# A change to a kernel

A Trainium2 kernel in raw Bass. Each change is traced through the code before it is run; then its result is given, and at the end why.

## The inputs

The reference program's inputs, by name, type and shape:

~~~text
L0_attn_x: float32 [2, 1024, 512]
L0_attn_w_qkv: float32 [768, 512]
L0_attn_b_qkv: float32 [768]
L0_attn_w_o: float32 [512, 512]
L0_attn_b_o: float32 [512]
L0_ffn_W: float32 [512, 512]
L0_ffn_lora_A: float32 [32, 512]
L0_ffn_lora_B: float32 [512, 32]
L0_ffn_magnitude: float32 [512]
L1_attn_w_qkv: float32 [768, 512]
L1_attn_b_qkv: float32 [768]
L1_attn_w_o: float32 [512, 256]
L1_attn_b_o: float32 [512]
L1_ffn_W_base: float32 [512, 512]
L1_ffn_b_base: float32 [512]
L1_ffn_W_router: float32 [8, 512]
L1_ffn_lora_A: float32 [8, 16, 512]
L1_ffn_lora_B: float32 [8, 512, 16]
~~~

## The kernel

This version passes the check below. Parts that the changes do not touch are left out, as marked.

~~~python
import itertools
from contextlib import ExitStack
import numpy as np
import concourse.bass as bass
from concourse import mybir
F32 = mybir.dt.float32
F32R = mybir.dt.float32r
BF16 = mybir.dt.bfloat16
U32 = mybir.dt.uint32
ALU = mybir.AluOpType
ACT = mybir.ActivationFunctionType
AX = mybir.AxisListType
P = 128
BATCH, SEQ, D = 2, 1024, 512
NT = SEQ // P
KC = D // P
HALF = 512
EPS = 1e-5
EXPERTS, RANK = 8, 16
ER = EXPERTS * RANK
NEG = -1e30
MOE_COLS = ER + EXPERTS + D
MOE_HALF = MOE_COLS // 2
BASE_FIRST = MOE_HALF - ER - EXPERTS
SHIFT_DELAY = 3
class Attention:
    def __init__(self, name, q_heads, kv_heads, dim, scale, row_tiles, rope, ahead, slack):
        self.name, self.dim, self.scale, self.rope = name, dim, scale, rope
# ... lines 29 to 99 left out
    def plan_products(self):
        first, second = [("v", t) for t in range(4)], [("v", t) for t in range(4, NT)]
# ... lines 102 to 107 left out
        self.begun = {k: sum(sum(n) for m, n in self.ring_in.items() if m <= k) for k in self.ring_in}
# ... lines 109 to 130 left out
    def plan_ring(self):
# ... lines 132 to 157 left out
        for s in range(total + self.lag + 4):
            for slot in range(self.slots):
                dst = self.ring_at[s][slot]
# ... lines 161 to 167 left out
                if slot == 0:
                    for c in range(2):
                        e = s - self.lag - 2 - self.last_step[c]
                        if e >= 0 and e % ns == 0 and e // ns < self.units:
                            dst.append(("norm", e // ns, c))
        self.ring = self.ring_first + [x for step in self.ring_at for slot in step for x in slot]
        self.ring_len = len(self.ring)
        self.norm_at = [i for i, item in enumerate(self.ring) if item[0] == "norm"]
A0 = Attention("rot", 32, 8, 16, 0.25, 2, True, ahead=1.07, slack=12)
A1 = Attention("std", 8, 8, 32, 1.0, 1, False, ahead=1.07, slack=12)
# ... lines 178 to 184 stand in the diff
WO_ATT = {WO0: A0, WO1: A1}
ATT_OF_CHAIN = {0: QKV0, 1: QKV1}
HOME = {FFN_A: "E", QKV0: "O", WO0: "O", FFN_B: "E", MOE_A: "X", QKV1: "O", WO1: "E", MOE_B: "O"}
STAT_SLOTS = 8
XN_SLOTS = 6
# ... lines 190 to 196 left out
        st, a = chain[-1], ATT[chain[-1]]
# ... lines 198 to 205 left out
TURNS = [it for ticks in TICKS for k in ticks for it in k.turns]
TURN_NO = {it: n for n, it in enumerate(TURNS)}
LN_NO = {it: n for n, it in enumerate([it for it in TURNS if it[0] in LN_RANK])}
# ... lines 209 to 213 left out
        self.sem = ctx.enter_context(nc.semaphore(name))
        self.per_seq = per_seq
    def at(self, b, n):
        return b * self.per_seq + n
def build(nc, x_in, W, scratch, k_rows, q_rows, k1_rows, q1_rows, out):
    ctx = ExitStack()
    with ctx:
        def sb(name, shape, dt=F32):
            return ctx.enter_context(nc.sbuf_tensor(name, shape, dt))
        def signal(name, per_seq):
            return Signal(nc, ctx, name, per_seq)
# ... lines 225 to 227 left out
        x = sb("x", [P, NT, D])
        features = sb("features", [P, KC * SEQ])
        xT = sb("xT", [P, 2, 2, KC, P], F32R)
        ops = sb("ops", [P, 20, SEQ], F32R)
        v_mem = sb("v_mem", [P, NT * 8 * 33])
        probs = sb("probs", [P, 6, 2, HALF])
        w_odd = sb("w_odd", [P, 2, KC * 768], F32R)
        wlora = sb("wlora", [P, D])
        bias_qk0 = sb("bias_qk0", [P, 5])
# ... lines 237 to 244 stand in the diff
        expert_no = sb("expert_no", [P, EXPERTS])
        minus_half = sb("minus_half", [P, 1])
        stats = sb("stats", [P, 2, 6])
        mv = sb("mv", [P, STAT_SLOTS, 2])
        var_eps = sb("var_eps", [P, STAT_SLOTS, 1])
        minus_mean = sb("minus_mean", [P, STAT_SLOTS, 1])
        rstd = sb("rstd", [P, STAT_SLOTS, 1])
        ln_bias = sb("ln_bias", [P, STAT_SLOTS, 1])
        top = sb("top", [P, 8])
        top_at = sb("top_at", [P, 8], U32)
# ... lines 255 to 266 left out
        at = [0]
# ... lines 268 to 276 left out
        ones = features[:, 2600:2728]
# ... lines 278 to 286 left out
        def weights(st, part):
            n = ATT[st].feats if st in ATT else MOE_COLS if st in MOE_RANK else D
            kc = 2 if st == WO1 else KC
            return regions[HOME[st]][part][:, 0:kc * n].rearrange("p (k n) -> p k n", k=kc)
        xT_group = {st: [ops_flat[:, n:n + 4096].rearrange("p (m k s) -> p m k s", m=2, k=KC) for n in first]
                    for st, first in ((QKV0, (4096, 12288)), (QKV1, (0, 8192)))}
        def rope_set(n):
            prods = features[:, 2048 * n:2048 * (n + 1)].rearrange("p (n s) -> p n s", n=4)
            hi, lo = (ops_flat[:, 2048 * n + 1024 * i:2048 * n + 1024 * (i + 1)].rearrange("p (m s) -> p m s", m=2)
# ... lines 296 to 299 left out
        def queries(a, u):
            first = 10240 + 2048 * (u % 3) if a is A0 else 4096 + 2048 * u
            return ops_flat[:, first:first + 2048].rearrange("p (c i s) -> p c i s", c=2, i=2)
        def keys(a, u, i):
            first = 16384 + 1024 * (u // 2) if a is A0 else 12288 + 1024 * (2 * u + i)
# ... lines 305 to 310 left out
        bank = ctx.enter_context(nc.psum_tensor("bank", [P, 8, 512], F32))
        turn = [bank[:, 0, :], bank[:, 1, :]]
        prod = [bank[:, 2:4, :], bank[:, 4:6, :]]
# ... lines 314 to 319 left out
        s_const = signal("const_ready", 0)
        s_pool = signal("pool_memsets", 0)
        gate_sum = signal("gate_sum", 2 * NT)
        staged = {n: ctx.enter_context(nc.semaphore(f"staged_{n}")) for n in ("ones", "wqkv0", "wo0", "base", "wqkv1", "wo1")}
        s_w = ctx.enter_context(nc.semaphore("biases_loaded"))
        s_qkv_bias = ctx.enter_context(nc.semaphore("qkv_biases_loaded"))
# ... lines 326 to 332 stand in the diff
        keys_second_done = signal("second_keys_loaded", 32)
        queries_first = signal("first_queries_loaded", 32)
        queries_in = [signal(f"queries_loaded{n}", (160, 192, 128)[n]) for n in range(3)]
# ... lines 336 to 340 left out
        chunks_of = [2 if st == WO1 else KC for st in range(8)]
        w_hi_ready = signal("w_hi_ready", sum(chunks_of))
# ... lines 343 to 354 left out
        xn_ready = signal("xn_ready", 6 * NT)
        turned = signal("turned", 8 * NT)
        xT_hi_ready = signal("xT_hi_ready", 8 * NT)
# ... lines 358 to 364 stand in the diff
        route_exp = signal("route_exp", 2 * NT * 2)
        route_sum = signal("route_sum", 2 * NT)
        route_inv = signal("route_inv", 2 * NT)
        route_second = signal("route_second", 2 * NT)
        base_added = signal("base_added", 2 * NT)
# ... lines 370 to 373 left out
        for st, a in ATT.items():
# ... lines 375 to 383 left out
            s["ones"] = signal(f"{n}_ones_loaded", 16 * a.row_tiles)
# ... lines 385 to 404 left out
        def rope_sums(eng, ops_of, b, n):
# ... lines 406 to 410 left out
            ops_of.tensor_tensor(prods[0:m, 1, :], prods[0:m, 1, :], prods[0:m, 2, :], ALU.add).then_inc(s["turned"].sem, 1)
# ... lines 412 to 419 left out
        def _(sp):
            sp.dma_start(dora_a, W["ffn_a"]).then_inc(s_ffn_in, 16)
            sp.dma_start(dora_b, W["ffn_b"]).then_inc(s_ffn_in, 16)
            sp.dma_start(eff, W["ffn_w"].rearrange("(k p) n -> p k n", p=P)).then_inc(s_ffn_in, 16)
            sp.dma_start(magnitude, W["mag"].partition_broadcast(P)).then_inc(s_ffn_in, 16)
# ... lines 425 to 428 left out
            def store_x(b):
                for t in range(NT):
                    sp.wait_ge(x_new.sem, x_new.at(b, UPD_RANK[MOE_B] * NT + t + 1))
                    sp.dma_start(out[b, t * P:(t + 1) * P, :], x[:, t, :]).then_inc(x_stored[t].sem, 16)
            def load_tables(b):
                sp.dma_start(cos_t, W["rope_cos"]).then_inc(tables_loaded.sem, 16)
                sp.dma_start(sin_t, W["rope_sin"]).then_inc(tables_loaded.sem, 16)
            def load_ones(st):
                a = ATT[st]
                sp.wait_ge(staged["ones"], 16)
                for r in range(a.row_tiles):
# ... lines 440 to 447 stand in the diff
                                 (bias_v[QKV1], W["bias_v1"].partition_broadcast(P))):
                    sp.dma_start(dst[:, :], src).then_inc(s_qkv_bias, 16)
            def load_weights(b, st):
                name = {QKV0: "wqkv0", QKV1: "wqkv1", WO0: "wo0", WO1: "wo1", MOE_A: "base", MOE_B: "base"}.get(st, "dora")
                if name in staged:
                    sp.wait_ge(staged[name], 16)
                sp.dma_start(weights(st, 1).bitcast(F32), scratch[name].rearrange("(k p) n -> p k n", p=P)
# ... lines 455 to 470 left out
            def store_rope(b, n):
                s, g, keys_only = qs[QKV0], 1 if n in (2, 3, 5) else 0, n in (0, 2)
                _, hi, lo = rope_set(n % 2)
                lanes, rows = (64, k_rows) if keys_only else (P, q_rows[16 * (n // 4):16 * (n // 4) + 16])
                rows = rows.rearrange("h (p m d) s -> p m h d s", p=3, m=2)
                sp.wait_ge(s["hi"].sem, s["hi"].at(b, n + 1))
# ... lines 477 to 480 left out
                sp.wait_ge(s["lo"].sem, s["lo"].at(b, n + 1))
# ... lines 482 to 484 left out
            def load_keys(b, g):
                sp.wait_ge(rope_stored[2 * g].sem, rope_stored[2 * g].at(b, 96))
                for r in range(2):
                    dst = all_keys(A0)[64 * r:64 * r + A0.part_rows, :].bitcast(F32).rearrange("p (n s) -> p n s", n=4)
# ... lines 489 to 521 left out
            def standard_operands(b):
                a, s = A1, qs[QKV1]
                for n, (j, g) in enumerate(blocks1):
                    rows = (k1_rows if j % 2 else q1_rows)[4 * (j // 2):4 * (j // 2) + 4].rearrange(
                        "h (p d) s -> p h d s", p=3)[:, :, :, HALF * g:HALF * (g + 1)]
                    hi, lo = (m.bitcast(F32) for m in high_low(n))
                    sp.wait_ge(s["hi"].sem, s["hi"].at(b, n + 1))
                    sp.dma_start(rows[0], hi).then_inc(block_stored[n].sem, 16)
                    sp.dma_start(rows[1 if j % 2 else 2], hi).then_inc(block_stored[n].sem, 16)
                    sp.wait_ge(s["read"].sem, s["read"].at(b, a.product_no("qk", j, g) + 1))
                    sp.dma_start(rows[2 if j % 2 else 1], lo).then_inc(block_stored[n].sem, 16)
# ... lines 533 to 535 left out
            def load_standard(b, n):
# ... lines 537 to 539 left out
                if j % 2:
                    first = 12288 + 4096 * (j // 2)
                    dst = ops_flat[0:A1.part_rows, first:first + 4096].bitcast(F32).rearrange("p (h s) -> p h s", h=4)
# ... lines 543 to 553 left out
            def stage(name):
                sp.dma_start(scratch[name], W[name]).then_inc(staged[name], 16)
# ... lines 556 to 558 left out
            sp.wait_ge(s_eff["ready"], KC)
            sp.dma_start(scratch["dora"].rearrange("(k p) n -> p k n", p=P), eff).then_inc(s_scratch, 16)
            sp.wait_ge(s_scratch, 16)
            for b in range(BATCH):
                after(b - 1, MOE_B)
# ... lines 564 to 567 left out
                    load_biases()
                rotated_operands(b)
                after(b, QKV0)
                for u in (1, 2):
# ... lines 572 to 577 stand in the diff
                load_ones(QKV1)
                standard_operands(b)
                after(b, QKV1)
                load_weights(b, WO1)
                load_weights(b, MOE_B)
                standard_attention(b)
                if b + 1 < BATCH:
                    after(b, WO1)
# ... lines 586 to 588 left out
                    load_x(b + 1)
            for t in range(NT):
                sp.wait_ge(x_stored[t].sem, x_stored[t].at(BATCH, 0))
        @block.tensor
# ... lines 593 to 599 stand in the diff
            for k in range(KC):
                pe.wait_ge(s_eff["sq"], k + 1)
                last = mm(bank[:, 4, :], ones, dora_sq[:, k, :], start=(k == 0), stop=(k == KC - 1))
            last.then_inc(s_eff["norm"], 1)
            def turn_x(b, st, t):
                n = TURN_NO[st, t]
                if st in WO_ATT:
                    if t == 0:
                        normed(QKV0 if st == WO0 else QKV1, b, pe)
                    src = features[:, t * D:(t + 1) * D]
                    kc = KC if st == WO0 else 2
                else:
                    l = LN_NO[st, t]
                    pe.wait_ge(xn_ready.sem, xn_ready.at(b, l + 1))
                    src, kc = xn[l % XN_SLOTS], KC
                wait(pe, xT_ready, b, n - 1)
                for k in range(kc):
                    last = nc.tensor.transpose(turn[n % 2][:, k * P:(k + 1) * P], src[:, k * P:(k + 1) * P], identf[:])
                last.then_inc(turned.sem, 1)
            def begin(b, st, t):
                n = product_no(st, t)
# ... lines 621 to 631 stand in the diff
                        between()
                return last
            def heads_product(b, st, kind, j, g=0, between=None):
                a, s = ATT[st], qs[st]
                m = a.product_no(kind, j, g) if kind == "qk" else a.product_no(kind, j)
                dst = qkv_banks[m % 3]
# ... lines 638 to 640 left out
                elif m < 3:
                    pe.wait_ge(x_new.sem, x_new.at(b, product_no(FFN_A if st == QKV0 else MOE_A, 7)))
                else:
                    pe.wait_ge(s["read"].sem, s["read"].at(b, m - 2))
                hi, lo = weights(st, 0), weights(st, 1)
                if kind == "qk":
                    x_hi, x_lo = xT_group[st][g][:, 0, :, :], xT_group[st][g][:, 1, :, :]
                    cols = slice(j * P, (j + 1) * P)
                    for k in range(KC):
                        mm(dst, hi[:, k, cols], x_hi[:, k, :], start=(k == 0), stop=False)
                        mm(dst, lo[:, k, cols], x_hi[:, k, :], start=False, stop=False)
                        last = mm(dst, hi[:, k, cols], x_lo[:, k, :], start=False, stop=(k == KC - 1))
                        if between is not None:
                            between()
                else:
                    tokens, n = slice(j % 4 * P, (j % 4 + 1) * P), a.kv_feats
                    x_hi, x_lo = xT_group[st][j // 4][:, 0, :, tokens], xT_group[st][j // 4][:, 1, :, tokens]
                    if a.rope:
# ... lines 659 to 664 left out
                        last = mm(wide, x_hi[:, KC - 1, :], both[:, :, KC - 1, :], start=False, stop=True)
                    else:
                        for k in range(KC):
                            mm(dst[:, 0:n], x_hi[:, k, :], hi[:, k, a.qk_feats:], start=(k == 0), stop=False)
                            mm(dst[:, 0:n], x_hi[:, k, :], lo[:, k, a.qk_feats:], start=False, stop=False)
                            last = mm(dst[:, 0:n], x_lo[:, k, :], hi[:, k, a.qk_feats:], start=False, stop=(k == KC - 1))
                last.then_inc(s["product"].sem, 1)
            def product(b, st, t):
                n = begin(b, st, t)
                if t == 0:
                    pe.wait_ge(w_ready.sem, w_ready.at(b, chunks_before(st + 1)))
                three_passes(prod[n % 2][:, 0, :], n, weights(st, 0), weights(st, 1)).then_inc(prod_ready.sem, 1)
            def expert_half(b, st, t, first, between=None):
                n = begin(b, st, t) if first else product_no(st, t)
# ... lines 679 to 686 stand in the diff
                r = MOE_RANK[st] * NT + t
                pe.wait_ge(hw_ready.sem, hw_ready.at(b, r + 1))
                nc.tensor.transpose(hw_turns[r % 2], hw[r % 2], identf[:]).then_inc(hw_turned.sem, 1)
            def lora(b, st, t):
                n, r = product_no(st, t), MOE_RANK[st] * NT + t
                pe.wait_ge(hwT_ready.sem, hwT_ready.at(b, r + 1))
                mm(prod[n % 2][:, 1, MOE_HALF:MOE_HALF + BASE_FIRST], hwT[r % 2], wlora[:, 0:BASE_FIRST], start=True, stop=True)
                mm(prod[n % 2][:, 0, 0:MOE_HALF], hwT[r % 2], wlora[:, BASE_FIRST:], start=False, stop=True
                   ).then_inc(prod_ready.sem, 1)
            def ring_item(b, st, i):
                a, s = ATT[st], qs[st]
                kind, u, n = a.ring[i]
                dst = ring[i % 3]
                if i >= 3:
                    ring_free(b, st, i)
                elif i == 0:
                    pe.wait_ge(x_new.sem, x_new.at(b, product_no(FFN_A if st == QKV0 else MOE_A, NT)))
                if kind == "max":
                    t, kp, w, heads_in, diag = a.max_banks[n]
                    operands_ready(b, st, u, t)
                    for h, (r, hi) in enumerate(heads_in):
                        rows = a.score_rows(r, a.part_rows)
                        last = mm(dst[:, h * w:(h + 1) * w], queries(a, u)[rows, t // 4, hi, t % 4 * P:(t % 4 + 1) * P],
                                  keys(a, u, hi)[rows, HALF * kp:HALF * kp + w], start=True, stop=True)
                elif kind == "shift":
                    m = 8 * a.unit_heads
                    pe.wait_ge(s["shift"].sem, s["shift"].at(b, 2 * u + n + 1))
                    last = nc.tensor.transpose(dst[0:m, 0:P], shifts[:, n, 0:m].bitcast(F32), identf[:])
                else:
                    c = 2 * u + n
                    pe.wait_ge(s["raw"].sem, s["raw"].at(b, c + 1))
                    for j in range(4):
                        last = nc.tensor.transpose(dst[:, j * P:(j + 1) * P],
                                                   heads_raw[:, c % 2, j * P:(j + 1) * P], identf[:])
                last.then_inc(s["ring_full"].sem, 1)
# ... lines 722 to 776 left out
            def attention(b, st):
# ... lines 778 to 785 left out
                def score(g, n):
# ... lines 787 to 794 left out
                    heads_of, cols = a.events[k_][n]
                    block, columns = slice(j * P, (j + 1) * P), slice(q0 - HALF * c, q0 - HALF * c + w)
                    if a.row_tiles == 1:
                        for i in heads_of:
                            rows = a.score_rows(0, a.part_rows + 2)
                            last = mm(scores[:, 2 * (e % 2) + i, 0:w], keys(a, u, i)[rows, block],
                                      queries(a, u)[rows, c, i, columns], start=True, stop=True)
                    else:
                        for r in range(2):
                            rows = a.score_rows(r, a.part_rows + 2)
                            dst = scores[:, 2 * (e % 2) + r, 0:cols].rearrange("p (i q) -> p i q", q=w)
                            last = mm(dst, keys(a, u, 0)[rows, block],
                                      queries(a, u)[rows, c, heads_of[0]:heads_of[-1] + 1, columns], start=True, stop=True)
                    last.then_inc(s["scored"].sem, 1)
                def value(g):
# ... lines 810 to 817 left out
                    for h, (r, i) in enumerate(a.heads):
                        e, n, first = a.probs_at(u, k_, r, i)
                        last = mm(heads[a.head_rows * h:a.head_rows * h + a.dim + 1, q0 - HALF * c:HALF],
                                  v[:, j, a.kv_head(u, r, i), :], probs[:, e % 6, n, first:first + w],
                                  start=(j == 0), stop=(j == 4 * c + 3))
                    last.then_inc(s["pv"].sem, 1)
                ring_items(len(a.ring_first) - count["ring"])
                pe.wait_ge(s["ones"].sem, s["ones"].at(b, 16 * a.row_tiles))
# ... lines 826 to 837 left out
            for b in range(BATCH):
                chain(b, 0)
                attention(b, QKV0)
                pe.wait_ge(s_w, 16 * 4)
# ... lines 842 to 845 left out
        def _(dve):
            V = nc.vector
            def statistics(b, st, t):
# ... lines 849 to 854 left out
                else:
                    dve.wait_ge(x_new.sem, x_new.at(b, (LN_RANK[st] - 1) * NT + t + 1))
# ... lines 857 to 860 left out
                V.tensor_scalar(var_eps[:, n % STAT_SLOTS, :], mv[:, n % STAT_SLOTS, 1:2], EPS, None, ALU.add
                                ).then_inc(ln_eps.sem, 1)
                V.tensor_scalar(minus_mean[:, n % STAT_SLOTS, :], mv[:, n % STAT_SLOTS, 0:1], -1.0, None, ALU.mult
                                ).then_inc(ln_minus.sem, 1)
            def turned_lo(b, st, t):
                n = TURN_NO[st, t]
                kc = chunks_of[st]
                dve.wait_ge(xT_hi_ready.sem, xT_hi_ready.at(b, n + 1))
                V.tensor_tensor(turned_into(st, t, 1), turn[n % 2][:, 0:kc * P].rearrange("p (k c) -> p k c", k=kc),
                                turned_into(st, t, 0).bitcast(F32), ALU.subtract).then_inc(xT_ready.sem, 1)
# ... lines 871 to 888 stand in the diff
                n, r = product_no(st, t), MOE_RANK[st] * NT + t
                logits = prod[n % 2][:, 1, ER:ER + EXPERTS]
                dve.wait_ge(hl_ready.sem, hl_ready.at(b, r + 1))
# ... lines 892 to 898 stand in the diff
                n, r = product_no(st, t), MOE_RANK[st] * NT + t
                dve.wait_ge(route_exp.sem, route_exp.at(b, 2 * (r + 1)))
                dve.wait_ge(numbers_ready.sem, numbers_ready.at(b, MOE_RANK[st] + 1))
                V.tensor_scalar(route[:, 1:2], route[:, 0:1], 1.0, 0.5, ALU.add, ALU.mult).then_inc(route_sum.sem, 1)
                V.tensor_scalar(gate[:, 1, :], numbers, top_atf[:, 1:2], route[:, 0:1], ALU.is_equal, ALU.mult
# ... lines 904 to 916 left out
            def heads_read(b, st, kind, j, g=0):
                a, s = ATT[st], qs[st]
                m = a.product_no(kind, j, g) if kind == "qk" else a.product_no(kind, j)
                src = qkv_banks[m % 3]
# ... lines 921 to 927 left out
                if kind == "v":
                    n = a.kv_feats
                    into, bias = values(a)[:, j, :, 0:a.dim], bias_v[st][:, :]
                    if a.rope:
                        V.tensor_tensor(v_rest[:, j % 2, :], src[:, n:2 * n], bias, ALU.add).then_inc(s["rest"].sem, 1)
                        dve.wait_ge(s["rest"].sem, s["rest"].at(b, j + 1))
                        bias = v_rest[:, j % 2, :]
                    V.tensor_tensor(into, src[:, 0:n].rearrange("p (h d) -> p h d", h=8),
                                    bias.rearrange("p (h d) -> p h d", h=8), ALU.add).then_inc(s["read"].sem, 1)
                elif a.rope:
# ... lines 938 to 940 left out
                    if n >= 2 and j in (0, 1, 3):
                        dve.wait_ge(s["lo"].sem, s["lo"].at(b, n - 1))
# ... lines 943 to 946 left out
                    for first, lanes in pieces:
                        for i, table in enumerate((cos, sin)):
                            last = V.scalar_tensor_tensor(prods[0:lanes.stop - lanes.start, first + i, :], src[lanes, :],
                                                          bias_qk0[lanes, j:j + 1], table[lanes, :], ALU.add, ALU.mult)
                    last.then_inc(s["read"].sem, 1)
                    if (j, g) in ropes and n < 4:
                        rope_sums(dve, V, b, n)
                else:
                    n = blocks1.index((j, g))
                    hi, lo = high_low(n)
                    dve.wait_ge(s["hi"].sem, s["hi"].at(b, n + 1))
# ... lines 958 to 987 left out
            def ring_read(b, st, i):
                a, s = ATT[st], qs[st]
                kind, u, n = a.ring[i]
                src = ring[i % 3]
                dve.wait_ge(s["ring_full"].sem, s["ring_full"].at(b, i + 1))
                if kind == "max":
                    t, kp, w, heads_in, diag = a.max_banks[n]
                    masked = u * len(a.masked_ops) + sum(len(m[3]) for m in a.max_banks[:n] if m[4])
                    for h, head in enumerate(heads_in):
                        dst = maxes[:, u % 2, kp, a.heads.index(head), t:t + 1]
                        part = src[:, h * w:(h + 1) * w]
                        if diag:
# ... lines 1000 to 1003 left out
                            V.tensor_tensor_reduce(unused[:, masked % 3, 0:w], part, causal[:, HALF - w:], 1.0, NEG,
                                                   ALU.add, ALU.max, dst).then_inc(s["max_done"].sem, 1)
                            masked += 1
                        else:
                            V.tensor_reduce(dst, part, AX.X, ALU.max).then_inc(s["max_done"].sem, 1)
                    if n + 1 in a.max_banks_of:
                        shift_parts(b, st, u, a.max_banks_of.index(n + 1))
                elif kind == "shift":
# ... lines 1012 to 1015 left out
                    V.tensor_copy(shiftT[0:m, n, :], src[0:m, 0:P]).then_inc(s["shiftT"].sem, 1)
                else:
# ... lines 1018 to 1021 left out
                    if c == 0 and a.rope:
                        dve.wait_ge(s["lo"].sem, s["lo"].at(b, 6))
# ... lines 1024 to 1026 left out
                    V.reciprocal(inv_sum[:, 0:4 * nh].unsqueeze(2), blocks[:, :, d:d + 1]).then_inc(s["inv"].sem, 1)
                    dve.wait_ge(s["inv"].sem, s["inv"].at(b, c + 1))
                    width = a.q_feats
                    dst = features[:, :].rearrange("p (t f) -> p t f", f=D)[
                        :, 4 * n:4 * n + 4, u * nh * d:(u + 1) * nh * d].rearrange("p t (h d) -> p t h d", h=nh)
                    V.tensor_tensor(dst, src.rearrange("p (t h r) -> p t h r", t=4, h=nh)[:, :, :, 0:d],
                                    inv_sum[:, 0:4 * nh].rearrange("p (t h) -> p t h", t=4).unsqueeze(3)
                                    .to_broadcast([P, 4, nh, d]), ALU.mult).then_inc(s["normed"].sem, 1)
# ... lines 1035 to 1037 left out
            def shift_parts(b, st, u, c):
# ... lines 1039 to 1044 left out
                    dve.wait_ge(s["shift_step"].sem, s["shift_step"].at(b, 3 * u + 2))
                hi = shifts[:, c, 0:m].rearrange("p (h t) -> p h t", h=nh)
                lo = shifts[:, c, m:2 * m].rearrange("p (h t) -> p h t", h=nh)
                V.tensor_scalar(hi, mx, -1.0, None, ALU.mult).then_inc(s["shift_step"].sem, 1)
# ... lines 1049 to 1054 stand in the diff
            for k in range(KC):
                dve.wait_ge(s_eff["ab"], k + 1)
                V.tensor_tensor(eff[:, k, :], bank[:, k, :], eff[:, k, :], ALU.add).then_inc(s_eff["sum"], 1)
            for k in range(KC):
                dve.wait_ge(s_eff["sum"], k + 1)
                V.tensor_tensor(dora_sq[:, k, :], eff[:, k, :], eff[:, k, :], ALU.mult).then_inc(s_eff["sq"], 1)
            begin_chain(0, 0)
            dve.wait_ge(s_eff["sqrt"], 1)
            V.reciprocal(dora_inv, dora_norm).then_inc(s_eff["inv"], 1)
            dve.wait_ge(s_eff["inv"], 1)
            V.scalar_tensor_tensor(dora_scale, dora_inv, 0.5, magnitude, ALU.mult, ALU.mult
                                   ).then_inc(s_eff["scale"], 1)
            dve.wait_ge(s_eff["scale"], 1)
            for k in range(KC):
                V.tensor_tensor(eff[:, k, :], eff[:, k, :], dora_scale, ALU.mult).then_inc(s_eff["ready"], 1)
            for k in range(KC):
                dve.wait_ge(w_hi_ready.sem, k + 1)
                V.tensor_tensor(weights(FFN_A, 1)[:, k, :], eff[:, k, :], weights(FFN_A, 0)[:, k, :].bitcast(F32),
                                ALU.subtract).then_inc(w_ready.sem, 1)
            for b in range(BATCH):
                if b > 0:
                    begin_chain(b, 0)
# ... lines 1077 to 1084 stand in the diff
                attention(b, QKV1)
                begin_chain(b, 2)
                chain(b, 2)
        @block.scalar
        def _(act):
            A = nc.scalar
            act.wait_ge(s_eff["norm"], 1)
            A.activation(dora_norm, bank[:, 4, :], ACT.Sqrt).then_inc(s_eff["sqrt"], 1)
            for k in range(KC):
                act.wait_ge(s_eff["ready"], k + 1)
                A.copy(weights(FFN_A, 0)[:, k, :], eff[:, k, :]).then_inc(w_hi_ready.sem, 1)
# ... lines 1096 to 1101 left out
            def split_chunk(b, st, k):
# ... lines 1103 to 1105 left out
                A.copy(weights(st, 0)[:, k, :], weights(st, 1)[:, k, :].bitcast(F32)).then_inc(w_hi_ready.sem, 1)
            def gate_exp(b, st, t):
                r = MOE_RANK[st] * NT + t
                act.wait_ge(route_top.sem, route_top.at(b, r + 1))
                A.activation(route[:, 0:1], top[:, 0:1], ACT.Exp, bias=top[:, 1:2], scale=-1.0).then_inc(route_exp.sem, 1)
# ... lines 1111 to 1116 left out
            def rope_high(b, n):
                s = qs[QKV0]
                prods, hi, _ = rope_set(n % 2)
# ... lines 1120 to 1123 left out
                A.copy(hi[0:m], prods[0:m, 0:2, :]).then_inc(s["hi"].sem, 1)
            def heads_high(b, j, g):
# ... lines 1126 to 1132 left out
                hi, _ = high_low(n)
                A.activation(hi, qkv_banks[m % 3], ACT.Identity, bias=bias_qk1[:, j:j + 1]).then_inc(s["hi"].sem, 1)
            def normalise(b, st, t):
# ... lines 1136 to 1147 left out
                A.activation(xn[n % XN_SLOTS], x[:, t, :], ACT.Identity, bias=ln_bias[:, i, :], scale=rstd[:, i, :]
                             ).then_inc(xn_ready.sem, 1)
# ... lines 1150 to 1177 left out
            def attention(b, st):
                a, s = ATT[st], qs[st]
                ns = len(a.steps)
                for g in range(a.units * ns + a.lag + 2):
# ... lines 1182 to 1193 left out
                    if g < a.units * ns:
                        u, k_ = divmod(g, ns)
                        for n, (_, cols) in enumerate(a.events[k_]):
# ... lines 1197 to 1200 left out
                            A.activation(probs[:, e % 6, :, 0:cols], scores[:, 2 * (e % 2):2 * (e % 2) + 2, 0:cols],
                                         ACT.Exp, scale=a.scale).then_inc(s["exp"].sem, 1)
# ... lines 1203 to 1209 left out
        def _(pool):
            G = nc.gpsimd
            def mask_tile(tile, fill_first, op, fill, i):
                G.memset(tile[:, :], fill_first).then_inc(s_pool.sem, 1)
                pool.wait_ge(s_pool.sem, i)
                return G.affine_select(out=tile[:, :], in_=tile[:, :], compare_op=op, fill=fill, base=0,
                                       pattern=[[-1, P]], channel_multiplier=1)
            mask_tile(identf, 0.0, ALU.not_equal, 1.0, 1).then_inc(s_const.sem, 1)
            G.memset(causal[:, :], 0.0).then_inc(s_pool.sem, 1)
            pool.wait_ge(s_pool.sem, 2)
            G.affine_select(out=causal[:, HALF - P:], in_=causal[:, HALF - P:], compare_op=ALU.is_ge, fill=NEG, base=0,
# ... lines 1221 to 1227 stand in the diff
                pool.wait_ge(w_hi_ready.sem, w_hi_ready.at(b, n))
                G.tensor_tensor(lo, lo.bitcast(F32), hi.bitcast(F32), ALU.subtract).then_inc(w_ready.sem, 1)
            def rstd_of(b, st, t):
                if st not in LN_RANK:
                    return
                n = LN_NO[st, t]
                pool.wait_ge(ln_eps.sem, ln_eps.at(b, n + 1))
                G.tensor_tensor(rstd[:, n % STAT_SLOTS, :], var_eps[:, n % STAT_SLOTS, :], minus_half[:, :], ALU.pow
                                ).then_inc(ln_rstd.sem, 1)
# ... lines 1237 to 1246 stand in the diff
                pool.wait_ge(turned.sem, turned.at(b, TURN_NO[st, 0] + 1))
                G.memset(values(a)[:, :, :, a.dim:a.dim + 1], 1.0).then_inc(s["v_ones"].sem, 1)
            def rope_low(b, n):
                s = qs[QKV0]
                prods, hi, lo = rope_set(n % 2)
                pool.wait_ge(s["hi"].sem, s["hi"].at(b, n + 1))
                m = rope_lanes[n]
                G.tensor_tensor(lo[0:m], prods[0:m, 0:2, :], hi[0:m].bitcast(F32), ALU.subtract).then_inc(s["lo"].sem, 1)
# ... lines 1255 to 1276 left out
            def attention(b, st):
                a, s = ATT[st], qs[st]
                ns = len(a.steps)
                for g in range(a.units * ns):
# ... lines 1281 to 1288 left out
                    for n, (_, cols) in enumerate(a.events[k_]):
                        e = u * a.unit_events + a.events_before[k_] + n
                        pool.wait_ge(s["exp"].sem, s["exp"].at(b, e + 1))
                        p = probs[:, e % 6, :, 0:cols].rearrange("p n (i q) -> p n i q", q=w)[:, :, :, 0:P]
                        pattern = [[0, 2], [0, cols // w], [1, P]] if cols > w else [[0, 2], [1, P]]
                        if cols == w:
                            p = probs[:, e % 6, :, 0:P]
                        G.affine_select(out=p, in_=p, compare_op=ALU.is_ge, fill=0.0, base=0,
                                        pattern=pattern, channel_multiplier=-1
                                        ).then_inc(s["masked"].sem, 1)
            for b in range(BATCH):
                chain(b, 0)
# ... lines 1301 to 1307 stand in the diff
_INS = ["L0_attn_x", "L0_attn_w_qkv", "L0_attn_b_qkv", "L0_attn_w_o", "L0_attn_b_o", "L0_ffn_W", "L0_ffn_lora_A",
        "L0_ffn_lora_B", "L0_ffn_magnitude", "L1_attn_w_qkv", "L1_attn_b_qkv", "L1_attn_w_o", "L1_attn_b_o",
        "L1_ffn_W_base", "L1_ffn_b_base", "L1_ffn_W_router", "L1_ffn_lora_A", "L1_ffn_lora_B"]
def kernel(**inputs):
    import concourse.bacc as bacc
    from concourse.bass_utils import run_bass_kernel_spmd
    a = {n: np.asarray(inputs[n]) for n in _INS}
    lora_a = a["L1_ffn_lora_A"].reshape(ER, D)
    inv_freq = (1.0 / np.float32(10000.0) ** (np.arange(0, 16, 2, dtype=np.float32) / np.float32(16))).astype(np.float32)
# ... lines 1317 to 1319 left out
    arrays = {
        "x": a["L0_attn_x"],
        "rope_cos": np.tile(cos.T, (16, 1)), "rope_sin": np.tile(sin.T, (16, 1)), "ones": np.ones((2, 8 * SEQ), np.float32),
        "ffn_w": a["L0_ffn_W"].T, "ffn_a": a["L0_ffn_lora_A"], "ffn_b": a["L0_ffn_lora_B"].T,
        "mag": a["L0_ffn_magnitude"],
        "wqkv0": a["L0_attn_w_qkv"].T[:, A0.feature_order()],
        "bias_qk0": b_qkv0[:A0.qk_feats].reshape(-1, P).T, "bias_v0": b_qkv0[A0.qk_feats:],
        "wo0": a["L0_attn_w_o"].T[A0.output_order()], "bo0": a["L0_attn_b_o"],
# ... lines 1328 to 1334 stand in the diff
    nc = bacc.Bacc("TRN2", target_bir_lowering=False, num_devices=1)
    w = {n[:-5]: nc.dram_tensor(n, v.shape, F32, kind="ExternalInput").ap() for n, v in arrays.items()}
    scratch = {n: nc.dram_tensor(f"staging_{n}", w[n].shape if n in w else (D, D), F32, kind="Internal").ap()
               for n in ("ones", "wqkv0", "wo0", "base", "wqkv1", "wo1", "dora")}
    out = nc.dram_tensor("out_dram", (BATCH, SEQ, D), F32, kind="ExternalOutput").ap()
    rows = [nc.dram_tensor(f"{n}_dram", shape, F32, kind="Internal").ap()
# ... lines 1341 to 1345 left out
~~~

## The check

Each version is built for the chip and then run in the instruction-level simulator with its race detector on. The run must end, and the outputs must be finite and agree with the reference within bounds. A version can fail by a data race, a semaphore race, a deadlock, NaN or inf, wrong values, a read of memory that it has not written, or a refusal by the build. The simulator fills memory that was never written with NaN and refuses most reads of bytes that still belong to an earlier tile. The race detector takes semaphore waits and drains, with what follows from them, as order. Queue order serves between TensorE's matmuls and transposes, except in the row-tile case below; on another engine it does not order a compute instruction's write after an earlier compute instruction's read, whatever the distance. It also counts as data races, when nothing orders them, two engines on one PSUM bank and 32-partition quadrant, reads included; two matmuls from different row tiles of one tiling mode into one bank and quadrant; and two Pool instructions in which different Q7 cores both read or both write the same 16 partitions, the cores being counted from each operand's start partition. A wait on an engine's compute instruction covers its earlier compute instructions. Most reads of SBUF or PSUM bytes last written under another tensor's name are refused, padding included.

## Change 1, to the kernel above

~~~diff
--- before.py
+++ after.py
@@ -178,7 +178,7 @@
 FFN_A, QKV0, WO0, FFN_B, MOE_A, QKV1, WO1, MOE_B = range(8)
 LN_RANK = {FFN_A: 0, QKV0: 1, FFN_B: 2, MOE_A: 3, QKV1: 4, MOE_B: 5}
 UPD_RANK = {FFN_A: 0, WO0: 1, FFN_B: 2, MOE_A: 3, WO1: 4, MOE_B: 5}
-BIAS_RANK = {WO0: 0, MOE_A: 1, WO1: 2, MOE_B: 3}
+BIAS_RANK = {WO0: 0, WO1: 1}
 MOE_RANK = {MOE_A: 0, MOE_B: 1}
 CHAINS = [[FFN_A, QKV0], [WO0, FFN_B, MOE_A, QKV1], [WO1, MOE_B]]
 ATT = {QKV0: A0, QKV1: A1}
@@ -237,8 +237,10 @@
         bias_qk1 = sb("bias_qk1", [P, 4])
         bias_v = {QKV0: sb("bias_v0", [P, 128]), QKV1: sb("bias_v1", [P, 256])}
         v_rest = sb("v_rest", [P, 2, 128])
-        bx = {WO0: sb("bo0", [P, D]), WO1: sb("bo1", [P, D]), MOE_A: sb("bbase", [P, D])}
-        bx[MOE_B] = bx[MOE_A]
+        bx = {WO0: sb("bo0", [P, D]), WO1: sb("bo1", [P, D])}
+        base_bias = sb("base_bias", [1, MOE_COLS])
+        base_pair = sb("base_pair", [2, MOE_COLS], F32R)
+        two_ones = sb("two_ones", [2, P], F32R)
         identf = sb("identf", [P, P])
         causal = sb("causal", [P, HALF], BF16)
         unused = sb("unused", [P, 3, HALF], BF16)
@@ -326,7 +328,7 @@
         s_scratch = ctx.enter_context(nc.semaphore("dora_weight_stored"))
         s_ffn_in = ctx.enter_context(nc.semaphore("ffn_inputs_loaded"))
         s_eff = {n: ctx.enter_context(nc.semaphore(f"eff_{n}")) for n in
-                 ("ab", "sum", "sq", "norm", "sqrt", "inv", "scale", "ready", "half_bias")}
+                 ("ab", "sum", "sq", "norm", "sqrt", "inv", "scale", "ready", "bias_high", "bias_low", "bias_pair")}
         w_loaded = [signal(f"w_loaded{st}", 16) for st in range(8)]
         tables_loaded = signal("tables_loaded", 32)
         keys_first_done = signal("first_keys_loaded", 32)
@@ -358,7 +360,7 @@
         xT_ready = signal("xT_ready", 8 * NT)
         prod_ready = signal("prod_ready", 6 * NT)
         x_new = signal("x_new", 6 * NT)
-        x_biased = signal("x_biased", 4 * NT)
+        x_biased = signal("x_biased", 2 * NT)
         hl_ready = signal("hl_ready", 2 * NT)
         route_top = signal("route_top", 2 * NT)
         route_at = signal("route_at", 2 * NT)
@@ -440,8 +442,9 @@
                     row, n = a.tile_rows * r + a.part_rows, all_keys(a).shape[1]
                     sp.dma_start(all_keys(a)[row:row + 2, :].bitcast(F32), scratch["ones"][:, 0:n]).then_inc(qs[st]["ones"].sem, 16)
             def load_biases():
-                for dst, src in ((bx[WO0], W["bo0"]), (bx[WO1], W["bo1"]), (bx[MOE_A], W["bbase"])):
+                for dst, src in ((bx[WO0], W["bo0"]), (bx[WO1], W["bo1"])):
                     sp.dma_start(dst[:, :], src.partition_broadcast(P)).then_inc(s_w, 16)
+                sp.dma_start(base_bias[:, :], W["bbase"]).then_inc(s_w, 16)
                 sp.dma_start(wlora[:, :], W["lora_b"]).then_inc(s_w, 16)
                 for dst, src in ((bias_qk0, W["bias_qk0"]), (bias_qk1, W["bias_qk1"]),
                                  (bias_v[QKV0], W["bias_v0"].partition_broadcast(P)),
@@ -572,6 +575,9 @@
                     load_queries(b, u, 0)
                     load_queries(b, u, 1)
                 load_weights(b, WO0)
+                if b == 0:
+                    sp.wait_ge(s_eff["bias_low"], 1)
+                    sp.dma_start(base_pair[1:2, :].bitcast(F32), base_bias[:, :]).then_inc(s_eff["bias_pair"], 16)
                 rotated_attention(b)
                 after(b, WO0)
                 load_weights(b, QKV1)
@@ -593,7 +599,7 @@
         def _(pe):
             mm = nc.tensor.matmul
             pe.wait_ge(s_ffn_in, 64)
-            pe.wait_ge(s_const.sem, 6)
+            pe.wait_ge(s_const.sem, 7)
             for k in range(KC):
                 mm(bank[:, k, :], dora_a[:, k * P:(k + 1) * P], dora_b, start=True, stop=True
                    ).then_inc(s_eff["ab"], 1)
@@ -621,11 +627,11 @@
                 pe.wait_ge(xT_ready.sem, xT_ready.at(b, TURN_NO[st, t] + 1))
                 wait(pe, x_new, b, n - 1)
                 return n
-            def three_passes(dst, n, hi, lo, lora=False, between=None):
+            def three_passes(dst, n, hi, lo, lora=False, between=None, begun=False):
                 x_hi, x_lo = xT[:, n % 2, 0, :, :], xT[:, n % 2, 1, :, :]
                 kc = hi.shape[1]
                 for k in range(kc):
-                    mm(dst, x_hi[:, k, :], hi[:, k, :], start=(k == 0), stop=False)
+                    mm(dst, x_hi[:, k, :], hi[:, k, :], start=(k == 0 and not begun), stop=False)
                     mm(dst, x_hi[:, k, :], lo[:, k, :], start=False, stop=False)
                     last = mm(dst, x_lo[:, k, :], hi[:, k, :], start=False, stop=(k == kc - 1 and not lora))
                     if between is not None:
@@ -679,8 +685,12 @@
                 if t == 0 and first:
                     pe.wait_ge(w_ready.sem, w_ready.at(b, chunks_before(st + 1)))
                 cols = slice(0, MOE_HALF) if first else slice(MOE_HALF, MOE_COLS)
-                last = three_passes(prod[n % 2][:, 1 if first else 0, 0:MOE_HALF], n, weights(st, 0)[:, :, cols],
-                                    weights(st, 1)[:, :, cols], lora=not first, between=between)
+                if b == 0 and st == MOE_A and t == 0 and first:
+                    pe.wait_ge(s_eff["bias_pair"], 16)
+                dst = prod[n % 2][:, 1 if first else 0, 0:MOE_HALF]
+                mm(dst, two_ones[:, :], base_pair[:, cols], start=True, stop=False)
+                last = three_passes(dst, n, weights(st, 0)[:, :, cols],
+                                    weights(st, 1)[:, :, cols], lora=not first, between=between, begun=True)
                 if first:
                     last.then_inc(hl_ready.sem, 1)
             def turn_hw(b, st, t):
@@ -871,18 +881,16 @@
             def epilogue(b, st, t):
                 n = product_no(st, t)
                 dve.wait_ge(prod_ready.sem, prod_ready.at(b, n + 1))
-                if st in BIAS_RANK:
-                    dve.wait_ge(x_biased.sem, x_biased.at(b, BIAS_RANK[st] * NT + t + 1))
-                    if st in MOE_RANK:
-                        first, rest = x[:, t, 0:BASE_FIRST], x[:, t, BASE_FIRST:]
-                        dve.wait_ge(base_added.sem, base_added.at(b, MOE_RANK[st] * NT + t + 1))
-                        V.scalar_tensor_tensor(first, prod[n % 2][:, 1, MOE_HALF:MOE_HALF + BASE_FIRST], 0.5, first,
-                                               ALU.mult, ALU.add)
-                        V.scalar_tensor_tensor(rest, prod[n % 2][:, 0, 0:MOE_HALF], 0.5, rest, ALU.mult, ALU.add
-                                               ).then_inc(x_new.sem, 1)
-                    else:
-                        V.tensor_tensor(x[:, t, :], prod[n % 2][:, 0, :], x[:, t, :], ALU.add).then_inc(x_new.sem, 1)
+                if st in MOE_RANK:
+                    first, rest = x[:, t, 0:BASE_FIRST], x[:, t, BASE_FIRST:]
+                    dve.wait_ge(base_added.sem, base_added.at(b, MOE_RANK[st] * NT + t + 1))
+                    V.scalar_tensor_tensor(first, prod[n % 2][:, 1, MOE_HALF:MOE_HALF + BASE_FIRST], 0.5, first,
+                                           ALU.mult, ALU.add)
+                    V.scalar_tensor_tensor(rest, prod[n % 2][:, 0, 0:MOE_HALF], 0.5, rest, ALU.mult, ALU.add
+                                           ).then_inc(x_new.sem, 1)
                 else:
+                    if st in BIAS_RANK:
+                        dve.wait_ge(x_biased.sem, x_biased.at(b, BIAS_RANK[st] * NT + t + 1))
                     V.tensor_tensor(x[:, t, :], prod[n % 2][:, 0, :], x[:, t, :], ALU.add
                                     ).then_inc(x_new.sem, 1)
             def routing(b, st, t):
@@ -892,7 +900,6 @@
                 V.max(top[:], logits).then_inc(route_top.sem, 1)
                 dve.wait_ge(route_top.sem, route_top.at(b, r + 1))
                 V.max_index(top_at[:], top[:], logits).then_inc(route_at.sem, 1)
-                dve.wait_ge(x_biased.sem, x_biased.at(b, BIAS_RANK[st] * NT + t + 1))
                 V.scalar_tensor_tensor(x[:, t, 0:BASE_FIRST], prod[n % 2][:, 1, ER + EXPERTS:MOE_HALF], 0.5,
                                        x[:, t, 0:BASE_FIRST], ALU.mult, ALU.add).then_inc(base_added.sem, 1)
             def weigh(b, st, t):
@@ -1049,6 +1056,7 @@
                 dve.wait_ge(s["shift_step"].sem, s["shift_step"].at(b, 3 * u + 1 + 2 * c))
                 V.scalar_tensor_tensor(lo, mx, -1.0, hi.bitcast(F32), ALU.mult, ALU.subtract).then_inc(s["shift"].sem, 1)
             V.memset(minus_half[:], -0.5).then_inc(s_const.sem, 1)
+            V.memset(two_ones[:, :], 1.0).then_inc(s_const.sem, 1)
             V.memset(ones, 1.0).then_inc(s_const.sem, 1)
             V.memset(heads, 0.0).then_inc(s_const.sem, 1)
             dve.wait_ge(s_ffn_in, 64)
@@ -1077,8 +1085,10 @@
                 chain(b, 0)
                 if b == 0:
                     dve.wait_ge(s_w, 16 * 4)
-                    V.tensor_scalar(bx[MOE_A][:, :], bx[MOE_A][:, :], 0.5, None, ALU.mult
-                                    ).then_inc(s_eff["half_bias"], 1)
+                    V.tensor_copy(base_pair[0:1, :], base_bias[:, :]).then_inc(s_eff["bias_high"], 1)
+                    dve.wait_ge(s_eff["bias_high"], 1)
+                    V.tensor_tensor(base_bias[:, :].bitcast(F32R), base_bias[:, :], base_pair[0:1, :].bitcast(F32), ALU.subtract
+                                    ).then_inc(s_eff["bias_low"], 1)
                 attention(b, QKV0)
                 begin_chain(b, 1)
                 chain(b, 1)
@@ -1221,7 +1231,7 @@
                             pattern=[[-1, P]], channel_multiplier=1).then_inc(s_const.sem, 1)
             G.iota(expert_no[:], pattern=[[1, EXPERTS]], base=0, channel_multiplier=0,
                    allow_small_or_imprecise_dtypes=True).then_inc(s_const.sem, 1)
-            pool.wait_ge(s_const.sem, 6)
+            pool.wait_ge(s_const.sem, 7)
             def split_chunk(b, st, k):
                 n = chunks_before(st) + k + 1
                 hi, lo = weights(st, 0)[:, k, :], weights(st, 1)[:, k, :]
@@ -1237,10 +1247,7 @@
             def bias_x(b, st, t):
                 if st not in BIAS_RANK:
                     return
-                if st in LN_RANK:
-                    pool.wait_ge(xn_ready.sem, xn_ready.at(b, LN_NO[st, t] + 1))
-                else:
-                    pool.wait_ge(x_new.sem, x_new.at(b, (UPD_RANK[st] - 1) * NT + t + 1))
+                pool.wait_ge(x_new.sem, x_new.at(b, (UPD_RANK[st] - 1) * NT + t + 1))
                 G.tensor_tensor(x[:, t, :], x[:, t, :], bx[st][:, :], ALU.add).then_inc(x_biased.sem, 1)
             def v_ones(b, st):
                 a, s = ATT[st], qs[st]
@@ -1301,7 +1308,6 @@
                 attention(b, QKV0)
                 if b == 0:
                     pool.wait_ge(s_w, 16 * 4)
-                    pool.wait_ge(s_eff["half_bias"], 1)
                 chain(b, 1)
                 attention(b, QKV1)
                 chain(b, 2)
@@ -1328,7 +1334,7 @@
         "wqkv1": a["L1_attn_w_qkv"].T[:, A1.feature_order()],
         "bias_qk1": b_qkv1[:A1.qk_feats].reshape(-1, P).T, "bias_v1": b_qkv1[A1.qk_feats:],
         "wo1": a["L1_attn_w_o"].T, "bo1": a["L1_attn_b_o"],
-        "base": np.concatenate([lora_a, a["L1_ffn_W_router"], a["L1_ffn_W_base"]], axis=0).T, "bbase": a["L1_ffn_b_base"],
+        "base": np.concatenate([lora_a, a["L1_ffn_W_router"], a["L1_ffn_W_base"]], axis=0).T, "bbase": np.concatenate([np.zeros(ER + EXPERTS, np.float32), a["L1_ffn_b_base"]])[None],
         "lora_b": a["L1_ffn_lora_B"].transpose(0, 2, 1).reshape(ER, D),
     }
     arrays = {f"{n}_dram": np.ascontiguousarray(v) for n, v in arrays.items()}
~~~

### Trace

1. The hunks in order.
- `BIAS_RANK` keeps WO0 and WO1, now ranks 0 and 1.
- `bx` loses its [P,512] base entry. New buffers: `base_bias` [1,648] F32, `base_pair` [2,648] F32R, `two_ones` [2,128] F32R.
- `s_eff` drops `half_bias` and gains `bias_high`, `bias_low`, `bias_pair`.
- `x_biased` has 16 counts per sequence instead of 32.
- `load_biases` loads `base_bias`. SP later copies it to row 1 of `base_pair`.
- The PE and Pool waits on `s_const` become 7.
- `three_passes` gains `begun`. `expert_half` waits on `bias_pair` once and issues a K=2 matmul first, in both halves.
- `epilogue` and `routing` lose the `x_biased` wait for MOE stages.
- DVE adds a memset, a copy and a subtract, and drops the halving.
- `bias_x` loses its `xn_ready` branch, and Pool loses the `half_bias` wait.
- The host pads `bbase` to (1,648).

2. Shapes. `MOE_COLS` = 128+8+512 = 648, `MOE_HALF` = 324, `BASE_FIRST` = 324-136 = 188. The host array is 136 zeros plus 512 values, one row of 648, the same shape as `base_bias`. The first half takes columns 0:324, so the 128 LoRA features and 8 logits receive zero and base columns 0:188 their own bias. The second half takes 324:648, which is base 188:512 and feeds `x[:, t, 188:]`. Alignment holds.

3. Scale. Before, 0.5*bias was added to x. Now the bias sits in the product, which both scalar_tensor_tensor instructions in `epilogue` and the one in `routing` multiply by 0.5. Does any part count it twice? `BASE_FIRST` columns 136:324 of bank 1 are added once, in `routing`. The epilogue's `first` adds only columns 324:512 of that bank, which hold LoRA alone. Each bias element arrives once.

4. High and low parts. `tensor_copy` rounds to F32R in row 0. After `wait_ge(s_eff["bias_high"], 1)` the subtract writes the rest over `base_bias`, element for element on the same addresses, rounded by the F32R output. Two rows of ones sum high and low. The copy to partition 1 uses a DMA, which may change partitions; no DVE operand starts at partition 1.

5. Could row 1 be copied or read early? SP waits `bias_low` >= 1 before the DMA. PE waits `bias_pair` >= 16 at b=0, MOE_A, t=0, first half, before any bias matmul. Row 0 is covered too, because `bias_low` follows the wait on `bias_high`. No later instruction printed rewrites any of the three buffers, so b=1 reads the same bytes.

6. Load counts on `s_w`: two bias loads, one `base_bias`, one `wlora`, giving 64. DVE, Pool and PE wait 16*4 = 64, the complete total, so the completion of some DMAs cannot stand in for others.

7. `s_const`: `minus_half`, `two_ones`, `ones` and `heads` on DVE, and the identity, causal and iota on Pool, make 4+3 = 7. Both printed waits are now 7, so no subset of increments meets them. PE's read of `two_ones` follows that wait. A wait in a left-out line cannot be judged.

8. Can SP's new wait deadlock? It comes after the loads for units 1 and 2 and the WO0 weights, and before `rotated_attention(0)`. DVE must finish `chain(0, 0)` and see `s_w` at 64, then reaches the bias instructions before its `attention(b, QKV0)`. Everything SP issues for the chain is ahead of the wait, and `load_biases()` is earlier still. What SP postpones belongs to attention, which DVE enters only after issuing the subtract. On the printed order no cycle forms.

9. PSUM for MOE_A, t=0. `begin` waits `xT_ready` and x_new for n-1, which frees `prod[n % 2]`; the bias matmul comes after it. It writes [128,324] with start=True, clearing the written bits of that bank over all four quadrants and setting them on its columns. With `begun=True` the k=0 pass has start=False and accumulates. The Trainium skill's PSUM page gives exactly that rule. The second half does the same in the other bank; LoRA's start=False matmul there still adds to set columns.

10. Does LoRA's start=True matmul in bank 1, columns 324:512, damage the first half? It clears bits, not data, and the first group has ended. For t=1 and t=7 of either MOE stage, the bank is cleared by the bias matmul again. The K=2 matmul starts at row 0 with K=128 matmuls after it, so there are not two different row tiles of one mode.

11. Removed waits: does DVE now overwrite x while ACT normalises it? `routing` waits `hl_ready` for r+1. PE produced that after `turn_x` waited `xn_ready` for the same tile, so the ACT read has finished. The DVE statistics read leads through `ln_eps`, Pool's `rstd_of` and ACT to the same `xn_ready`. The epilogue's write to `first` also waits `base_added`, and `rest` waits `prod_ready`.

12. Did Pool depend on its lost `xn_ready` wait, for example before overwriting slot n%8 of `rstd`? For QKV1, n-8 is the same tile of MOE_A. DVE's `statistics` waits the MOE_A `x_new`, which came after `prod_ready`, hence after PE's `xn_ready`; Pool then waits `ln_eps`. For MOE_A the FFN_B tile gives the same chain. Transitive order replaces the wait. For DVE overwriting `var_eps`, Pool's earlier read precedes that same `xn_ready`.

13. `bias_x` for WO0 waits x_new at 0*8+t+1, for WO1 at 3*8+t+1. The latter writes x after QKV1's normalisation, which is ordered by Pool's attention waits on ACT's `exp`. `x_biased` counts 1..8 and 9..16 in b=0, 17..32 in b=1, matching per_seq 16.

14. Space: 2592+2592+512-2048 = +3648 bytes per partition. The printed buffers add up to roughly 200000 bytes against about 212992, but left-out declarations prevent a total. Semaphores grow by two; their total is also unseen.

15. Legality. The moving operand is [2,324] and the stationary [2,128], both F32R at partition 0, output 1296 bytes in one bank. Row 1 enters through a `.bitcast(F32)` DMA, carrying bits already rounded. The direct `V.memset(two_ones[:, :], 1.0)` on F32R is the one form without a printed twin. The Trainium skill does not say whether it is refused; 1.0 itself needs no rounding.

16. Weighing. No ordering or value fault was found. The riskiest access is the early DVE write to `x[:, t, 0:BASE_FIRST]`, closed by `hl_ready` following PE's wait on `xn_ready`. What remains is a possible build refusal, over the F32R memset or over unseen space. The forecast is a pass.

Verdict before the run: it passes the check (chance of passing: 75 in 100).

### Result

The version was refused by the build.

~~~text
AssertionError: memset: ap has dtype dt.float32r, which MEMSET cannot write (the compiler back end fails NEFF generation with NCC_IXCG864, an ISA check); memset a float32 bitcast of the access pattern instead, ap.bitcast(dt.float32), which fills it with the constant's float32 bits (a float32r matmul truncates the low 12 mantissa bits of whatever the tile holds)
  line 1349, in kernel: build(nc, w.pop("x"), w, scratch, *rows, out)
  line 855, in build: @block.vector
  line 1059, in _: V.memset(two_ones[:, :], 1.0).then_inc(s_const.sem, 1)
~~~

## Trying a fix

Step 15 names this form. The message's line 1059, inside `@block.vector` (line 855), is `V.memset(two_ones[:, :], 1.0)`; `two_ones` is declared F32R, the dt.float32r that MEMSET cannot write. The memset needs a float32 view, and no other printed added line memsets an F32R tile.

~~~diff
--- before.py
+++ after.py
@@ -1057,5 +1057,5 @@
                 V.scalar_tensor_tensor(lo, mx, -1.0, hi.bitcast(F32), ALU.mult, ALU.subtract).then_inc(s["shift"].sem, 1)
             V.memset(minus_half[:], -0.5).then_inc(s_const.sem, 1)
-            V.memset(two_ones[:, :], 1.0).then_inc(s_const.sem, 1)
+            V.memset(two_ones[:, :].bitcast(F32), 1.0).then_inc(s_const.sem, 1)
             V.memset(ones, 1.0).then_inc(s_const.sem, 1)
             V.memset(heads, 0.0).then_inc(s_const.sem, 1)
~~~

The float32 view writes the bits of 1.0, whose low 12 mantissa bits are zero, so truncation in the matmul loses nothing. The seven `s_const` increments and the byte totals are unchanged. The refusal came after the printed declarations and inside the vector block, which makes an earlier space refusal unlikely. Remaining risks are the later F32R subtract over `base_bias`, orders that `x_biased` gave to left-out lines, and unseen `s_const` waits. A pass is likelier. Chance of passing: 77 in 100.

The patched version passed the check.

The run confirms the cure: the same Vector memset now fills `two_ones` through a float32 view, and the bias matmul stays as the change planned it. No order is added, and no overlap or part of the change is given up. It also settles the subtract over `base_bias`, the space and the unseen `s_const` waits for the check; the patched version was not run on a chip. The printed lines show no other place to mend.

## Why change 1 failed

The deciding rule comes from the build's own message: a memset's legality depends on the dtype of its access pattern, and float32r is not one that it may write, whatever the constant. Before the change the base bias reached x without a matmul, so it needed no float32r tile of ones; the memsets on tiles declared in print wrote F32 or BF16.

On a chip. The build refuses this version, so no program exists and nothing reaches a chip.

The trace in hindsight. Step 15 reached the exact line, called it "the one form without a printed twin", and then left it open. Step 16 still forecast a pass, treating an unsettled legality as probably harmless. The printed code showed the contrast: the other memsets whose tiles are declared in print write F32 or BF16, while float32r tiles are filled by copies, activations, arithmetic, or a DMA through `.bitcast(F32)`. The remark that 1.0 needs no rounding answered a question about values, not about which dtypes the instruction may write.

Calling the memset the one form without a twin was also wrong: the subtract's output `base_bias[:, :].bitcast(F32R)`, a float32r view of an F32 tile, has no twin in the printed kernel either. The patched version keeps it, and the build accepts it.

Step 12 claimed too much. It took LN number n-8 to be the same tile of the preceding stage, but `LN_NO` follows `TURNS`, whose interleaving comes from lines left out. That reuse argument was not established in print, though the patched version passes without the removed wait. The counts of steps 6, 7 and 14 hold.

To carry over. When a change adds a memset, check the dtype of the access pattern it writes: the builder refuses float32r whatever the constant is. An operand form with no accepted twin in the code should count against a pass until a rule settles it.
